# A change to a kernel

A Trainium2 kernel in raw Bass. Each change is traced through the code before it is run; then its result is given, and at the end why.

## The inputs

From the reference program:

~~~python
kernel_name = 'mk_recurrent_d1_jaxref_r8_36ad3b'
~~~

The reference program's inputs, by name, type and shape:

~~~text
L0_attn_X: float32 [2, 1024, 256]
L0_attn_S_n: float32 [2, 256]
L0_attn_W_Q: float32 [256, 256]
L0_attn_hh_b: float32 [256]
L0_attn_gn_weight: float32 [256]
L0_attn_gn_bias: float32 [256]
L0_ffn_Wr: float32 [32, 256]
L0_ffn_br: float32 [32]
L0_ffn_W1: float32 [32, 128, 256]
L0_ffn_W2: float32 [32, 256, 128]
L0_ffn_Ws1: float32 [256, 256]
L0_ffn_Ws2: float32 [256, 256]
~~~

## The kernel

This version passes the check below. Parts that the changes do not touch are left out, as marked.

~~~python
import numpy as np
import concourse.bass as bass
from concourse import mybir
from contextlib import ExitStack
ALU = mybir.AluOpType
ACT = mybir.ActivationFunctionType
AX = mybir.AxisListType
PE_ONLY = [mybir.EngineType.PE]
F32 = mybir.dt.float32
F16 = mybir.dt.float16
I32 = mybir.dt.int32
P = 128
B, T, D = 2, 1024, 256
KC = D // P
E, M = 32, 128
SH = 256
NS = SH // M
N = NS + E
G, EG = 8, E // 8
KG, K = 4, 6
NT = B * T // P
J = 4
NCH = NT // J
# ... lines 24 to 28 left out
DENSE = (4, 2, 0, 0)
BLOCKS = [c for c in range(NCH) if DENSE[c]]
dense_tiles = lambda c: range(c * J, c * J + DENSE[c])
routed_tiles = lambda c: range(c * J + DENSE[c], (c + 1) * J)
ROUTED = [j for c in range(NCH) for j in routed_tiles(c)]
NR = len(ROUTED)
ROUTED_CHUNKS = [c for c in range(NCH) if len(routed_tiles(c))]
seeds_of = lambda b: slice(E * sum(DENSE[c] for c in BLOCKS[:b]), E * sum(DENSE[c] for c in BLOCKS[:b + 1]))
experts_in = lambda c: J // DENSE[c]
first_routed = lambda c: sum(len(routed_tiles(i)) for i in range(c))
PAIRS = NT // 2
TILES = (K * P * NR + E * (P - 1)) // P
# ... lines 41 to 50 left out
HRING = 4
YRING = 9
KRING = 3
# ... lines 54 to 61 stand in the diff
SCALE = 2.5
MARK = 4.0
NONE = -1.0
MAGIC = 0x5F3759DF
RBITS = 10
TURNS = (P * NR + (1 << RBITS) - 1) >> RBITS
# ... lines 68 to 73 left out
def units():
    early = [("dense", BLOCKS[0], u) for u in range(NS)]
    early += [("shared", c, u) for c in ROUTED_CHUNKS for u in range(NS)]
    dense = [("dense", BLOCKS[0], u) for u in range(NS, N)]
    dense += [("dense", c, u) for c in BLOCKS[1:] for u in range(0, N, experts_in(c))]
    out = list(early)
# ... lines 80 to 86 stand in the diff
            return ctx.enter_context(nc.sbuf_tensor(name, shape, dt))
        def bank(name, shape, dt=F32):
            return ctx.enter_context(nc.psum_tensor(name, shape, dt))
        def sem(name):
            return ctx.enter_context(nc.semaphore(name))
        xs = sb("xs", [P, NT, D])
        xn16 = sb("xn16", [P, NT, 2, D], F16)
        xh = sb("xh", [P, 2, KC, NT * P], F16)
        wt = sb("wt", [P, N, 2, WCOLS], F16)
        acc = xs
        sm = xn16[:, :, :, :].rearrange("p j h d -> p j (h d)").bitcast(F32)
# ... lines 98 to 100 left out
        yk = stage[:, 0:KRING * K * D].rearrange("p (n k d) -> p n k d", k=K, d=D)
# ... lines 102 to 104 left out
        hd_of = lambda p: sm[:, p // J * 2 * J + p % J:p // J * 2 * J + p % J + J + 1:J, :]
        cst = sb("cst", [P, 3 * P + NR * K + 1 + E])
        ident = cst[:, 0:P]
        iota = cst[:, 2 * P:3 * P]
        code = cst[:, 3 * P:3 * P + NR * K].rearrange("p (i k) -> p i k", k=K)
        no_place = cst[:, 3 * P + NR * K:3 * P + NR * K + 1]
        incl_at = 3 * P + NR * K + 1
        id16 = sb("id16", [P, P], F16)
        tri16 = sb("tri16", [P, P], F16)
        incl16 = sb("incl16", [E, E], F16)
        iota6 = sb("iota6", [P, P, K], F16)
        ones16 = sb("ones16", [P, P], F16)
        wr_sb = sb("wr_sb", [P, KC, E])
        wrhi = sb("wrhi", [P, KC, E], F16)
        wrlo = sb("wrlo", [P, KC, E], F16)
        br_sb = sb("br_sb", [1, E])
        brhi = sb("brhi", [1, E], F16)
        brlo = sb("brlo", [1, E], F16)
        gate_bc = sb("gate_bc", [P, GRING, CH])
        wqhi = sb("wqhi", [P, KC, D], F16)
        wqlo = sb("wqlo", [P, KC, D], F16)
        hbs = sb("hbs", [P, D])
        gn_sb = sb("gn_sb", [P, 4])
# ... lines 128 to 133 stand in the diff
        vare = sb("vare", [P, NT])
        power = sb("power", [P, J])
        gseed = sb("gseed", [P, sum(DENSE) * E])
        gwork = sb("gwork", [P, sum(DENSE) * E])
        shift = sb("shift", [P, NT])
# ... lines 139 to 157 left out
        gate = sb("gate", [P, NT, E])
        tz = sb("tz", [P, 2, D])
        gt = tz[0:E, :, :].rearrange("e j d -> e (j d)")
# ... lines 161 to 177 left out
        wk = sb("wk", [P, NR, K])
# ... lines 179 to 188 left out
        xb = xgt[:, :].bitcast(F32).rearrange("p (j d) -> p j d", d=D)
# ... lines 190 to 199 left out
        flat_g = flat(0)
        prefix = flat(2)
        x_landed = [sem(f"x_landed{c}") for c in range(NCH)]
# ... lines 203 to 212 left out
        yk_landed = [sem(f"yk_landed{s}") for s in range(KRING)]
        x_again = [sem(f"x_again{c}") for c in range(NCH)]
# ... lines 215 to 222 left out
        xlo_ready = sem("xlo_ready")
# ... lines 224 to 232 left out
        gt_ready = sem("gt_ready")
# ... lines 234 to 255 left out
        shared_out = sem("shared_out")
        y_out = sem("y_out")
        y_act = sem("y_act")
        sum_done = sem("sum_done")
# ... lines 260 to 265 stand in the diff
        hd_ready = sem("hd_ready")
        hsq_ready = sem("hsq_ready")
# ... lines 268 to 276 stand in the diff
        dense_at = [k for k, u in enumerate(UNITS) if u[0] == "dense" and u[2] >= NS]
        dense_no = {k: n for n, k in enumerate(dense_at)}
        def width(k):
            kind, i, u = UNITS[k]
            return P * (len(tiles_of(i)) if kind == "slots" else J if kind == "dense" else J - DENSE[i])
        pairs_of = lambda tiles: [tiles[h:h + 2] for h in range(0, len(tiles), 2)]
        leaves = {}
        for k, (kind, i, u) in enumerate(UNITS):
            if kind == "slots":
                leaves[k] = pairs_of(tiles_of(i))
            elif kind == "shared" and u == NS - 1:
                leaves[k] = pairs_of(routed_tiles(i))
        exits = [(k, h) for k in sorted(leaves) for h in range(len(leaves[k]))]
# ... lines 290 to 302 stand in the diff
        VAR_AT = lambda p: Q_AT(p) + 4
        ROOT_AT = lambda h: VAR_AT(HALF * h + HALF - 1) + 1
        NORM_AT = lambda p: ROOT_AT(p // HALF) + NEWTON + p % HALF
        TURN_AT = lambda p: BIAS_AT(PAIRS - 1) + 1 + 2 * p
# ... lines 307 to 325 stand in the diff
        FINISH = sorted(range(NT), key=sums_at)
        finish_at, after = {}, 0
        for j in FINISH:
            after = finish_at[j] = max(sums_at(j), after + 1)
# ... lines 330 to 338 stand in the diff
        act_relus = lambda k: sum(by_act(i) for i in range(k))
        def wait_relu(engine, k):
            if by_act(k):
                engine.wait_ge(relu_act, act_relus(k + 1))
            else:
                engine.wait_ge(relu_dve, k + 1 - act_relus(k + 1))
        low_by_dve = lambda k: k >= POOL_LOWS
        dve_lows = lambda k: sum(low_by_dve(i) for i in range(k))
        def wait_lo(engine, k):
            if low_by_dve(k):
                engine.wait_ge(lo_dve, dve_lows(k + 1))
            else:
                engine.wait_ge(lo_pool, k + 1 - dve_lows(k + 1))
        def wait_split(engine, s):
            if s < POOL_STEPS:
                engine.wait_ge(wlo_pool, s + 1)
            else:
                engine.wait_ge(wlo_dve, s - POOL_STEPS + 1)
        def wait_y(engine, v):
            if exit_by_act(*slot_exits[v]):
                engine.wait_ge(y_act, y_act_before(v + 1))
            else:
                engine.wait_ge(y_out, v + 1 - y_act_before(v + 1))
        left_at = lambda i: i + (1 if i == LAST else 2)
# ... lines 363 to 368 left out
        def wait_bank(engine, *use):
            n = use_no[use]
            if n < 3:
                engine.wait_ge(shared_out, len(shared_no))
                engine.wait_ge(gt_ready, len(BLOCKS))
            else:
                wait_y(engine, store_no[uses[n - 3]])
        @block.sync
        def _(sp):
# ... lines 378 to 380 left out
            def load_w(s):
                if s >= WRING:
                    wait_split(sp, s - WRING)
                at = s * WSTEP * WCOLS
                sp.dma_start(wst[:, s % WRING, :, :].rearrange("p a w -> p (a w)"), wts[:, at:at + WSTEP * WCOLS])\
                  .then_inc(w_landed[s % WRING], 16)
            def turn_slots(g):
                own = tiles_of(g)
                if g == 0:
                    sp.wait_ge(x_placed, 16 * NR * K)
                    sp.wait_ge(place_ready, 1)
                    sp.wait_ge(wqlo_ready, 1)
                if g >= TRING:
                    sp.wait_ge(l1_done, unit_at[("slots", g - TRING, 0)] + 1)
                sp.dma_start_transpose(xt[:, g % TRING, :, 0:len(own) * P], xtab[own[0] * P:(own[-1] + 1) * P, :])\
                  .then_inc(xt_landed[g % TRING], 16)
            def load_gate(n):
                if n >= GRING:
                    wait_relu(sp, dense_at[n - GRING])
                kind, c, u = UNITS[dense_at[n]]
                w = P * DENSE[c]
                sp.dma_start(gate_bc[:, n % GRING, :].rearrange("p (u w) -> p u w", w=w),
                             gtab[BLOCKS.index(c), u - NS:u - NS + experts_in(c), 0:w].partition_broadcast(P))\
                  .then_inc(g_landed[n % GRING], 16)
            def load_again(c):
# ... lines 406 to 412 stand in the diff
                sp.dma_start(dst, src).then_inc(consts_landed, 16)
            for c in range(1, NCH):
# ... lines 415 to 417 left out
            for dst, src in ((wq_sb[:, :, :], wq), (hbs[:, :], hh_b.partition_broadcast(P)), (gn_sb[:, :], gn),
                             (cos_sb[:, :, :], cos), (sin_sb[:, :, :], sin)):
                sp.dma_start(dst, src).then_inc(branch_landed, 16)
            def store_gates(b):
                sp.wait_ge(gt_ready, b + 1)
                sp.dma_start(gtab[b, :, 0:P * DENSE[BLOCKS[b]]], gt[:, 0:P * DENSE[BLOCKS[b]]]).then_inc(gt_stored, 16)
            sp.wait_ge(zero_ready, 1)
            own_rows = xtab.rearrange("(p n) w -> p (n w)", p=P)
            for n in range(0, TILES, CLEAR):
                sp.dma_start(own_rows[:, n * 2 * D:(n + CLEAR) * 2 * D], zeros).then_inc(x_cleared, 16)
# ... lines 428 to 430 left out
            sp.wait_ge(gt_stored, 16)
# ... lines 432 to 436 left out
            for k in range(EARLY, END + 1):
# ... lines 438 to 441 left out
                if k == GATES_AT + 2:
                    store_gates(1)
                    sp.wait_ge(gt_stored, 16 * len(BLOCKS))
# ... lines 445 to 455 left out
            for s in range(J):
                sp.wait_ge(out_stored[s], 16 * (NT // J))
        @block.gpsimd
        def _(pool):
            def row_rstd(c):
                cols = slice(c * J, (c + 1) * J)
                pool.wait_ge(var_ready, c + 1)
                nc.gpsimd.tensor_tensor(rstd[:, cols], vare[:, cols], power[:, :], ALU.pow).then_inc(root_ready, 1)
            def low_x(c):
                for j in range(c * J, (c + 1) * J):
                    pool.wait_ge(xhi_ready, j + 1)
                    nc.gpsimd.tensor_tensor(xn16[:, j, 1, :], xn[:, j % J, :], xn16[:, j, 0, :], ALU.subtract)\
                      .then_inc(xlo_ready, 1)
# ... lines 469 to 478 left out
            def gate_root(b):
                c = BLOCKS[b]
                pool.wait_ge(gate_ready, b + 1)
                own = gate[:, c * J:c * J + DENSE[c], :].rearrange("p j e -> p (j e)")
# ... lines 483 to 520 left out
            def place_x(i, k):
                nc.gpsimd.indirect_dma_start(xtab, bass.IndirectOffsetOnAxis(slot[:, i, k:k + 1], 0),
                                             xn16[:, ROUTED[i], :, :].rearrange("p h d -> p (h d)"), None)\
                  .then_inc(x_placed, 16)
            def place_y(v):
                own = leaves[slot_exits[v][0]][slot_exits[v][1]]
                wait_y(pool, v)
                for q, a in enumerate(own):
                    nc.gpsimd.indirect_dma_start(ytab, bass.IndirectOffsetOnAxis(place_of[:, a:a + 1], 0),
# ... lines 530 to 546 stand in the diff
            for i in range(NR):
                for k in range(K):
                    place_x(i, k)
            pool.wait_ge(place_ready, 1)
            for v in range(len(slot_exits)):
                place_y(v)
            for s in range(YRING):
                pool.wait_ge(y_stored[s], 16 * sum(len(leaves[k][h]) for k, h in slot_exits[s::YRING]))
# ... lines 555 to 565 stand in the diff
            def normalise(c):
                act.wait_ge(rstd_ready, c + 1)
                for j in range(c * J, (c + 1) * J):
                    if j >= J:
                        act.wait_ge(xlo_ready, j - J + 1)
                    nc.scalar.activation(xn[:, j % J, :], xs[:, j, :], ACT.Identity, scale=rstd[:, j:j + 1],
# ... lines 572 to 575 left out
            def high_x(j):
                act.wait_ge(xn_ready, j + 1)
                nc.scalar.activation(xn16[:, j, 0, :], xn[:, j % J, :], ACT.Copy).then_inc(xhi_ready, 1)
# ... lines 579 to 586 stand in the diff
                    act.wait_ge(picked, c - 1)
                nc.scalar.activation(th[:, c % 2, :, :].rearrange("p j e -> p (j e)"), flat_q[:, 0:J * E], ACT.Tanh,
                                     scale=0.5 / WR_SCALE).then_inc(th_ready, 1)
            def high_w(s):
                act.wait_ge(w_landed[s % WRING], 16 * (s // WRING + 1))
                if s < SCALED:
                    act.wait_ge(w_scaled, s + 1)
                    nc.scalar.activation(wt[:, s * WSTEP:(s + 1) * WSTEP, 0, :], wst[:, s % WRING, :, :], ACT.Copy)\
                      .then_inc(whi_ready, 1)
                elif s < POOL_STEPS:
                    nc.scalar.activation(wst[:, s % WRING, :, :], wst[:, s % WRING, :, :], ACT.Copy, scale=W_SCALE)
                    act.drain()
                    nc.scalar.activation(wt[:, s * WSTEP:(s + 1) * WSTEP, 0, :], wst[:, s % WRING, :, :], ACT.Copy)\
                      .then_inc(whi_ready, 1)
                else:
                    nc.scalar.activation(wt[:, s * WSTEP:(s + 1) * WSTEP, 0, :], wst[:, s % WRING, :, :], ACT.Copy,
                                         scale=W_SCALE).then_inc(whi_ready, 1)
            def copy_gates(b):
                n = DENSE[BLOCKS[b]]
# ... lines 606 to 614 stand in the diff
                    wait_lo(act, k - HP)
                nc.scalar.activation(hf[:, k % HP, 0:width(k)], hp[:, k % HP, 0:width(k)], ACT.Relu).then_inc(relu_act, 1)
            def square(k):
                gated = k in dense_no
                wait_relu(act, k)
                nc.scalar.activation(hf[:, k % HP, 0:width(k)], hf[:, k % HP, 0:width(k)], ACT.Square,
                                     scale=W_SCALE ** (-0.5 if gated else -1.0))
            def high(k):
                act.drain()
                nc.scalar.activation(hhi[:, k % HRING, 0:width(k)], hf[:, k % HP, 0:width(k)], ACT.Copy)\
                  .then_inc(hi_done, 1)
            def leave_shared(k):
                for h, own in enumerate(leaves[k]):
                    act.wait_ge(l2_done, exit_no[k, h] + 1)
                    nc.scalar.activation(acc[:, own[0]:own[-1] + 1, :], rot[:, shared_bank(h), 0:len(own), :], ACT.Copy,
                                         scale=1.0 / W_SCALE).then_inc(shared_out, 1)
            def leave_slots(k, h):
                own, v = leaves[k][h], store_no[k, h]
# ... lines 633 to 635 left out
                nc.scalar.activation(ysb[:, v % YRING, 0:len(own), :], rot[:, bank_of[k, h], 0:len(own), :], ACT.Copy).then_inc(y_act, 1)
            def leave_sum(c):
                for h, own in enumerate(pairs_of(dense_tiles(c))):
# ... lines 639 to 652 stand in the diff
            nc.scalar.activation(brhi[:, :], br_sb[:, :], ACT.Copy, scale=WR_SCALE)
            nc.scalar.activation(wrhi[:, :, :], wr_sb[:, :, :], ACT.Copy, scale=WR_SCALE).then_inc(consts_ready, 1)
            nc.scalar.activation(tri16[:, :], cst[:, P:2 * P], ACT.Copy)
            nc.scalar.activation(incl16[:, :], cst[0:E, incl_at:incl_at + E], ACT.Copy)
            nc.scalar.activation(iota6[:, :, :], iota.unsqueeze(2).broadcast_to([P, P, K]), ACT.Copy).then_inc(consts_ready, 1)
            def early(k):
# ... lines 659 to 670 left out
            early(0)
# ... lines 672 to 674 left out
            early(1)
# ... lines 676 to 678 left out
            for k in range(2, EARLY):
                early(k)
                if k - 2 in leaves:
# ... lines 682 to 685 left out
                if k == 6:
                    act.wait_ge(branch_landed, 16 * 5)
                    nc.scalar.activation(wqhi[:, :, :], wq_sb[:, :, :], ACT.Copy, scale=WQ_SCALE).then_inc(wq_ready, 1)
            for k in range(EARLY, END):
# ... lines 690 to 696 left out
                if k - 2 in leaves and UNITS[k - 2][0] == "shared":
# ... lines 698 to 701 left out
                    for b in range(1, len(BLOCKS)):
                        copy_gates(b)
# ... lines 704 to 709 stand in the diff
                for p in pairs_at(k, MEAN_AT):
                    act.wait_ge(hd_ready, p + 1)
                    nc.scalar.activation(hh[:, :, :], hd_of(p), ACT.Square).then_inc(hsq_ready, 1)
                for p in pairs_at(k, SM_AT):
                    act.wait_ge(st_ready, p + 1)
                    for ch in range(KC):
                        op = nc.scalar.activation(sm[:, p // J * 2 * J + ch * J + p % J, :],
                                                  bp[:, ch, :], ACT.Identity,
                                                  scale=gn_sb[:, ch:ch + 1], bias=gn_sb[:, 2 + ch:3 + ch])
                    op.then_inc(sm_ready, 1)
# ... lines 720 to 725 stand in the diff
        def _(pe):
            def transpose_x(i):
                if i >= 2:
                    pe.wait_ge(xh_ready, i - 1)
                for q in range(2):
                    j = 2 * i + q
                    pe.wait_ge(xlo_ready, j + 1)
                    for half in range(2):
                        for kc in range(KC):
                            mm = nc.tensor.transpose(turned(i % 2)[:, q, half * KC + kc, :],
                                                     xn16[:, j, half, kc * P:(kc + 1) * P], id16[:, :])
                mm.then_inc(xt_ready, 1)
            def router(c):
                pe.wait_ge(xh_ready, 2 * c + 2)
                if c > 0:
# ... lines 741 to 747 stand in the diff
                        nc.tensor.matmul(o, own[:, 0, kc, :], wrlo[:, kc, :], start=False, stop=False)
                        nc.tensor.matmul(o, own[:, 1, kc, :], wrhi[:, kc, :], start=False, stop=False)
                        mm = nc.tensor.matmul(o, own[:, 0, kc, :], wrhi[:, kc, :], start=False, stop=(kc == KC - 1))
                mm.then_inc(logits_ready, 1)
            def turn_gates(b):
                pe.wait_ge(groot_ready, b + 1)
                if b > 0:
                    pe.wait_ge(eoff_ready, 1)
                    pe.wait_ge(gt_ready, b)
                for q in range(DENSE[BLOCKS[b]]):
                    mm = nc.tensor.transpose(flat_g[0:E, q * P:(q + 1) * P], root[:, q, :], ident)
                mm.then_inc(gt_turned, 1)
            def count_before(c):
                n0, n1 = first_routed(c), first_routed(c + 1)
                pe.wait_ge(selm_ready, ROUTED_CHUNKS.index(c) + 1)
# ... lines 763 to 770 left out
            def count():
                pe.wait_ge(th_ready, NCH)
# ... lines 773 to 780 left out
            def experts():
                pe.wait_ge(gt_ready, 1)
# ... lines 783 to 785 left out
            def place(tiles):
                for i in tiles:
                    pe.wait_ge(one_ready, i + 1)
                    for k in range(K):
                        mm = nc.tensor.matmul(flat_q[:, 0:TILES], one_b[:, i % OHRING, :, k], one_a[:, i % OHRING, k, 0:TILES],
                                              start=(i == 0 and k == 0), stop=(i == NR - 1 and k == K - 1),
                                              skip_group_check=True)
                    mm.then_inc(one_used, 1)
            weights = wt[:, :, :, :].rearrange("p n h w -> p (n h w)")
            W2 = D
            LO = WCOLS
            at = {}
            def first(k):
# ... lines 799 to 801 left out
                if kind == "slots":
# ... lines 803 to 806 left out
                    at[k] = nc.values_load_multi_w_load_instructions(
                        eoff[0:1, tiles[0]:tiles[0] + len(tiles)], engines=PE_ONLY, min_val=NS * WOFF,
                        max_val=(N - 1) * WOFF,
                        skip_runtime_bounds_check_because="the vector engine holds it between these")[1]
                    for q, a in enumerate(tiles):
                        pe.wait_ge(xt_landed[i % TRING], 16 * (i // TRING + 1))
                        o = hp[:, k % HP, q * P:(q + 1) * P]
                        for kc in range(KC):
                            hi = weights[:, bass.ds(at[k][q] + kc * M, M)]
                            lo = weights[:, bass.ds(at[k][q] + (LO + kc * M), M)]
                            nc.tensor.matmul(o, hi, xt[:, i % TRING, kc, q * P:(q + 1) * P], start=(kc == 0), stop=False)
                            nc.tensor.matmul(o, hi, xt[:, i % TRING, KC + kc, q * P:(q + 1) * P], start=False, stop=False)
                            mm = nc.tensor.matmul(o, lo, xt[:, i % TRING, kc, q * P:(q + 1) * P], start=False, stop=(kc == KC - 1))
                else:
                    wait_split(pe, u // WSTEP)
                    own = slice(0, DENSE[i]) if kind == "dense" else slice(DENSE[i], J)
                    experts = range(u, u + (experts_in(i) if kind == "dense" else 1))
                    w = width(k) // len(experts)
                    for n, e in enumerate(experts):
# ... lines 826 to 832 stand in the diff
                mm.then_inc(l1_done, 1)
            def second_slots(k, h):
                own = leaves[k][h]
                wait_lo(pe, k)
                wait_bank(pe, k, h)
                for q, a in enumerate(own):
                    o = rot[:, bank_of[k, h], q, :]
                    s = a - tiles_of(UNITS[k][1])[0]
                    cols = slice(s * P, (s + 1) * P)
                    hi = weights[:, bass.ds(at[k][s] + W2, D)]
                    lo = weights[:, bass.ds(at[k][s] + (LO + W2), D)]
                    nc.tensor.matmul(o, hhi[:, k % HRING, cols], hi, start=True, stop=False, skip_group_check=True)
                    nc.tensor.matmul(o, hlo[:, k % HRING, cols], hi, start=False, stop=False, skip_group_check=True)
                    mm = nc.tensor.matmul(o, hhi[:, k % HRING, cols], lo, start=False, stop=True, skip_group_check=True)
# ... lines 847 to 853 stand in the diff
                        pe.wait_ge(shared_out, before[-1] + 1)
                    elif h == 1:
                        pe.wait_ge(eoff_ready, 1)
                    for q in range(len(own)):
# ... lines 858 to 864 stand in the diff
                            mm = nc.tensor.matmul(o, hhi[:, s, hcols], lo, start=False, stop=(u == NS - 1),
                                                  skip_group_check=True)
                    mm.then_inc(l2_done, 1)
            def second_dense(k):
                kind, c, u = UNITS[k]
                wait_lo(pe, k)
                if u == 0 and c != BLOCKS[0]:
                    pe.wait_ge(sum_out, sum(1 for i, h in sums if i < c))
                w = P * DENSE[c]
                for n in range(experts_in(c)):
                    e = u + n
# ... lines 876 to 882 stand in the diff
                        mm = nc.tensor.matmul(o, hhi[:, k % HRING, hcols], lo, start=False, stop=(e == N - 1),
                                              skip_group_check=True)
# ... lines 885 to 890 stand in the diff
                else:
# ... lines 892 to 900 stand in the diff
                                              skip_group_check=True)
                mm.then_inc(q_ready, 1)
            def turn_branch(p):
                pe.wait_ge(hnorm_ready, p + 1)
                if p > 0:
                    pe.wait_ge(sm_ready, p)
                else:
                    pe.wait_ge(hpre_ready, PAIRS)
                for ch in range(KC):
                    for half in range(2):
                        mm = nc.tensor.transpose(bp[:, ch, half * P:(half + 1) * P], hd_of(p)[:, half, ch * P:(ch + 1) * P], ident)
# ... lines 912 to 914 left out
            for c in range(NCH):
# ... lines 916 to 920 left out
            for k in range(2, NU + 3):
# ... lines 922 to 929 left out
                    count()
                if k == 6:
# ... lines 932 to 938 stand in the diff
                if 2 <= k < NU:
                    first(k)
                before = UNITS[k - 2][0] if 2 <= k < NU + 2 else ""
                if k >= 3 and UNITS[k - 3][0] == "dense":
                    second_dense(k - 3)
                if before == "shared" and k - 2 in leaves:
                    second_shared(k - 2)
                for i in leaving(k):
                    if i != LAST:
                        second_slots(i, 0)
# ... lines 949 to 954 stand in the diff
                    turn_branch(p)
        @block.vector
        def _(dve):
            def spread(c):
# ... lines 959 to 966 left out
                cols = slice(c * J, (c + 1) * J)
                nc.vector.tensor_scalar(vare[:, cols], mv[:, cols, 1], 1e-5, None, ALU.add).then_inc(var_ready, 1)
            def shifts(c):
                cols = slice(c * J, (c + 1) * J)
                dve.wait_ge(root_ready, c + 1)
                nc.vector.scalar_tensor_tensor(shift[:, cols], mv[:, cols, 0], -1.0, rstd[:, cols], ALU.mult, ALU.mult)\
                  .then_inc(rstd_ready, 1)
            def pick(c):
                dve.wait_ge(th_ready, c + 1)
                dve.drain()
                nc.vector.tensor_scalar(ss[:, :, :], th[:, c % 2, :, :], 0.5, 0.5, ALU.mult, ALU.add)
# ... lines 978 to 1012 left out
            def weigh(c):
                own = gate[:, c * J:(c + 1) * J, :]
# ... lines 1015 to 1023 left out
                if c in BLOCKS:
                    cols = seeds_of(BLOCKS.index(c))
# ... lines 1026 to 1029 left out
                    nc.vector.tensor_scalar(gseed[:, cols].bitcast(I32), gwork[:, cols].bitcast(I32), -1.0, float(MAGIC),
                                            ALU.mult, ALU.add).then_inc(gate_ready, 1)
# ... lines 1032 to 1043 left out
            def rotate(p):
                dve.wait_ge(q_ready, p + 1)
                part = p % J
# ... lines 1047 to 1054 left out
            def add_bias(p):
# ... lines 1056 to 1060 left out
                nc.vector.scalar_tensor_tensor(hpre[:, :, ROPE:D], bp[:, :, ROPE:D], 0.0, bias(ROPE, D),
                                               ALU.max, ALU.add).then_inc(hpre_ready, 1)
            def group_mean(p):
# ... lines 1064 to 1066 left out
                if p == 0:
                    dve.wait_ge(x_placed, 16 * NR * K)
                nc.vector.scalar_tensor_tensor(grouped(hd_of(p)), per_group(gmean), -1.0 / GW, grouped(hh),
                                               ALU.mult, ALU.add).then_inc(hd_ready, 1)
# ... lines 1071 to 1073 left out
            def group_root(step):
                dve.drain()
                if step == 0:
                    nc.vector.tensor_scalar(gvar, gvar, 1.0 / GW, 1e-5, ALU.mult, ALU.add)
# ... lines 1078 to 1080 left out
                    nc.vector.tensor_scalar(grstd.bitcast(I32), ghalf, -1.0, float(MAGIC), ALU.mult, ALU.add)
                else:
# ... lines 1083 to 1086 left out
                    nc.vector.scalar_tensor_tensor(grstd, gnewt, 1.5, grstd, ALU.add, ALU.mult)
# ... lines 1088 to 1091 left out
            def slot_gates(i):
                n = min(2, NR - i)
                j = ROUTED[i]
                e = eq[:, 0:n, :, :]
                nc.vector.tensor_tensor(e, dest[:, i:i + n, :].unsqueeze(2).broadcast_to([P, n, K, E]),
                                        top_s[:, i:i + n, 0:K].unsqueeze(3).broadcast_to([P, n, K, E]), ALU.is_equal)
# ... lines 1098 to 1104 stand in the diff
                w = width(k)
                o, z = hf[:, k % HP, 0:w], hp[:, k % HP, 0:w]
                if k in dense_no:
# ... lines 1108 to 1117 left out
            def leave_slots(k, h):
                own, v = leaves[k][h], store_no[k, h]
                dve.wait_ge(l2_done, exit_no[k, h] + 1)
                if v >= YRING:
                    dve.wait_ge(y_stored[v % YRING], 32 * (v // YRING))
# ... lines 1123 to 1138 stand in the diff
                if i >= OHRING:
                    dve.wait_ge(one_used, i - OHRING + 1)
# ... lines 1141 to 1147 left out
            def read_places():
                dve.wait_ge(one_used, NR)
# ... lines 1150 to 1152 left out
                nc.vector.tensor_scalar(spare, iota[:, 0:TILES], no_place, None, ALU.add)
                dve.drain()
                nc.vector.scalar_tensor_tensor(spare, flat_q[:, 0:TILES], 0.0, spare, ALU.is_equal, ALU.mult)
                nc.vector.scalar_tensor_tensor(number, number, float(SPAN), which, ALU.mult, ALU.add)
                dve.drain()
                nc.vector.scalar_tensor_tensor(place_of[:, :], number, float(-F32_EXP0), spare, ALU.add, ALU.add)\
                  .then_inc(place_ready, 1)
            def gate_root(step):
                c = BLOCKS[1]
                own = gate[:, c * J:c * J + DENSE[c], :].rearrange("p j e -> p (j e)")
# ... lines 1163 to 1212 left out
            nc.vector.tensor_scalar(slot[:, :, :], top_s[:, :, 0:K], -1.0, None, ALU.add).then_inc(slot_ready, 1)
# ... lines 1214 to 1222 left out
            nc.vector.tensor_scalar(eoff[:, :], eoff[:, :], float(NS * WOFF), None, ALU.add).then_inc(eoff_ready, 1)
# ... lines 1224 to 1233 left out
            for k in range(EARLY, END):
# ... lines 1235 to 1258 left out
                for i in range(0, NR, 2):
# ... lines 1260 to 1263 left out
                for p in pairs_at(k, ROT_AT):
                    rotate(p)
                for p in pairs_at(k, BIAS_AT):
                    add_bias(p)
                for p in pairs_at(k, MEAN_AT):
# ... lines 1269 to 1273 left out
                        group_root(k - ROOT_AT(h) + 1)
                for p in pairs_at(k, VAR_AT):
# ... lines 1276 to 1283 stand in the diff
    from concourse.bass_utils import run_bass_kernel_spmd
    arr = lambda a: np.asarray(a)
# ... lines 1286 to 1288 left out
    w1 = w1.reshape(N, M, KC, P).transpose(3, 0, 2, 1).reshape(P, N, D)
# ... lines 1290 to 1295 left out
    token = P * np.arange(NR)[None, :, None] + rows[:, None, None]
    exponent = K * (token >> RBITS) + np.arange(K)[None, None, :] - EXP0
    code = (1 + (token & (1 << RBITS) - 1) / (1 << RBITS)) * 2.0 ** exponent
    consts = np.concatenate([
        np.eye(P), rows[:, None] < rows[None, :], np.tile(rows, (P, 1)), code.reshape(P, NR * K),
# ... lines 1301 to 1303 left out
    gn = np.concatenate([arr(L0_attn_gn_weight).reshape(KC, P).T, arr(L0_attn_gn_bias).reshape(KC, P).T], axis=1)
    arrays = {
        "x": flat(arr(L0_attn_X).reshape(NT, P, D)),
# ... lines 1307 to 1325 left out
~~~

## The check

Each version is built for the chip and then run in the instruction-level simulator with its race detector on. The run must end, and the outputs must be finite and agree with the reference within bounds. A version can fail by a data race, a semaphore race, a deadlock, NaN or inf, wrong values, a read of memory that it has not written, or a refusal by the build. The simulator fills memory that was never written with NaN and refuses most reads of bytes that still belong to an earlier tile.

## Change 1, to the kernel above

~~~diff
--- before.py
+++ after.py
@@ -54,8 +54,8 @@
 OHRING = 4
 CLEAR = 7
 GRING = 3
-LEAD = 27
-ADDS = 4
+LEAD = 30
+AMONG = (5, 8, 11, 14, 17, 20)
 W_SCALE = 64.0
 WQ_SCALE = 256.0
 WR_SCALE = 64.0
@@ -80,7 +80,9 @@
     out += dense[:LEAD]
     for g in range(GROUPS):
         out.append(("slots", g, 0))
-    return out + dense[LEAD:], len(early)
+        if g in AMONG:
+            out.append(dense[LEAD + AMONG.index(g)])
+    return out + dense[LEAD + len(AMONG):], len(early)
 def build(nc, x, wts, wr, br, wq, hh_b, gn, cos, sin, consts, out, xtab, ytab, gtab):
     with ExitStack() as ctx:
         def sb(name, shape, dt=F32):
@@ -128,6 +130,7 @@
         cos_sb = sb("cos_sb", [P, T // P, ROPE])
         sin_sb = sb("sin_sb", [P, T // P, ROPE])
         xn = sb("xn", [P, J, D])
+        xq = xn[:, :, :].rearrange("p j d -> p (j d)").bitcast(F16).rearrange("p (b g n) -> p b g n", b=2, g=2 * KC)
         stats = sb("stats", [P, NT, 6])
         mv = sb("mv", [P, NT, 2])
         rstd = sb("rstd", [P, NT])
@@ -260,6 +263,7 @@
         sum_out = sem("sum_out")
         wq_ready = sem("wq_ready")
         wqlo_ready = sem("wqlo_ready")
+        xq_ready = sem("xq_ready")
         q_ready = sem("q_ready")
         hpre_ready = sem("hpre_ready")
         hh_ready = sem("hh_ready")
@@ -268,9 +272,13 @@
         hnorm_ready = sem("hnorm_ready")
         st_ready = sem("st_ready")
         sm_ready = sem("sm_ready")
-        yk_used = sem("yk_used")
+        yk_weighed = sem("yk_weighed")
+        yk_dve = sem("yk_dve")
+        yk_pool = sem("yk_pool")
+        wk_ready = sem("wk_ready")
         tz_ready = sem("tz_ready")
-        rows_ready = sem("rows_ready")
+        rows_dve = sem("rows_dve")
+        rows_pool = sem("rows_pool")
         UNITS, EARLY = units()
         NU = len(UNITS)
         unit_at = {u: k for k, u in enumerate(UNITS)}
@@ -290,13 +298,13 @@
         exit_no = {kh: n for n, kh in enumerate(exits)}
         slot_exits = [kh for kh in exits if UNITS[kh[0]][0] == "slots"]
         store_no = {kh: v for v, kh in enumerate(slot_exits)}
-        exit_by_act = lambda k, h: h == 1 and UNITS[k][1] % 2 == 1 and len(leaves[k]) > 1
+        exit_by_act = lambda k, h: h == 1
         y_act_before = lambda v: sum(exit_by_act(*kh) for kh in slot_exits[:v])
         shared_bank = lambda h: 1 + h
         shared_no = {kh: v for v, kh in enumerate(kh for kh in exits if kh not in store_no)}
         sums = [(c, h) for c in BLOCKS for h in range(len(pairs_of(dense_tiles(c))))]
         last_of = {c: unit_at[("dense", c, N - experts_in(c))] for c in BLOCKS}
-        Q_AT = lambda p: EARLY + LEAD + 3 * p
+        Q_AT = lambda p: EARLY + LEAD - 4 + 3 * p
         ROT_AT = lambda p: Q_AT(p) + 1
         BIAS_AT = lambda p: Q_AT(p) + 2
         MEAN_AT = lambda p: Q_AT(p) + 3
@@ -307,19 +315,24 @@
         SM_AT = lambda p: TURN_AT(p) + 1
         WK_AT = lambda i: EARLY + LEAD + 3 + i
         HOT_AT = lambda i: EARLY + 1 + 2 * i
-        HOT_END = HOT_AT(NR - 1) + 2
+        PLACE_AT = lambda i: HOT_AT(i) + 2
+        HOT_END = PLACE_AT(NR - 1) + 1
         GROOT_AT = lambda n: EARLY + 10 + 2 * n
         GATES_AT = GROOT_AT(NEWTON) + 1
         assert HOT_END < Q_AT(0) and GATES_AT + 3 < EARLY + LEAD
         assert SM_AT(PAIRS - 1) < NU and ROOT_AT(0) + NEWTON - 1 <= VAR_AT(HALF)
         assert all(TURN_AT(p) > NORM_AT(p) for p in range(PAIRS))
         LAST = unit_at[("slots", GROUPS - 1, 0)]
-        ADD_AT = LAST + 8
-        adds_by = lambda k: max(0, min(NR * K, ADDS * (k - ADD_AT + 1)))
+        ADD_AT = LAST + 6
+        TILE_AT = lambda i: ADD_AT + i // 2 * 2
+        by_pool = lambda i: i % 2 == 1
+        dve_tiles = lambda i: sum(not by_pool(n) for n in range(i))
+        pool_tiles = lambda i: sum(by_pool(n) for n in range(i))
+        steps_of = lambda i, k: range((k - TILE_AT(i)) * K // 2, (k - TILE_AT(i) + 1) * K // 2) if 0 <= k - TILE_AT(i) < 2 else ()
         def sums_at(j):
             pair = j // (2 * J) * J + j % J
             if j in ROUTED:
-                whole = ADD_AT + (K * (ROUTED.index(j) + 1) + ADDS - 1) // ADDS
+                whole = TILE_AT(ROUTED.index(j)) + 2
             else:
                 whole = last_of[j // J] + 4
             return max(whole, SM_AT(pair) + 1)
@@ -330,9 +343,21 @@
         finishing = lambda k: [j for j in FINISH if finish_at[j] == k]
         END = after + 2
         AGAIN = sorted(range(NCH), key=lambda c: min(finish_at[j] for j in range(c * J, (c + 1) * J)))
+        finish_by_pool = lambda j: j not in ROUTED or by_pool(ROUTED.index(j))
+        pool_rows = lambda f: sum(finish_by_pool(j) for j in FINISH[:f])
+        def wait_rows(engine, f):
+            if finish_by_pool(FINISH[f]):
+                engine.wait_ge(rows_pool, pool_rows(f + 1))
+            else:
+                engine.wait_ge(rows_dve, f + 1 - pool_rows(f + 1))
+        def wait_added(engine, i):
+            if by_pool(i):
+                engine.wait_ge(yk_pool, pool_tiles(i + 1))
+            else:
+                engine.wait_ge(yk_dve, dve_tiles(i + 1))
         block = ctx.enter_context(nc.Block())
         pairs_at = lambda k, at: [p for p in range(PAIRS) if at(p) == k]
-        by_quad = lambda a: a[:, :, :, :].rearrange("p h k (c r jj) -> p h k c r jj", c=NCH, jj=J)
+        by_tiles = xh[:, :, :, :].rearrange("p h k (c jj r) -> p h k c jj r", c=NCH, jj=J)
         x_chunk = lambda a, c: a[c * J:(c + 1) * J].rearrange("n p d -> (n p) d").rearrange("(r jj) d -> r jj d", jj=J)
         x_tile = lambda a, j: a.rearrange("n p d -> (n p) d").rearrange("(c r jj) d -> c jj r d", c=NCH, jj=J)[j // J, j % J]
         by_act = lambda k: k < EARLY or UNITS[k][0] == "slots"
@@ -406,7 +431,7 @@
                 sp.wait_ge(l1_done, LAST + 1)
                 sp.dma_start(xb[:, c * J:(c + 1) * J, :], x_chunk(x, c)).then_inc(x_again[c], 16)
             def store_out(f):
-                sp.wait_ge(rows_ready, f + 1)
+                wait_rows(sp, f)
                 sp.dma_start(x_tile(out, FINISH[f]), xb[:, FINISH[f], :]).then_inc(out_stored[f % J], 16)
             load_x(0)
             for dst, src in ((cst[:, :], consts), (wr_sb[:, :, :], wr), (br_sb[:, :], br)):
@@ -530,17 +555,26 @@
                                                  ysb[:, v % YRING, q, :], None).then_inc(y_stored[v % YRING], 16)
             def load_results(i):
                 if i >= KRING:
-                    pool.wait_ge(yk_used, K * (i - KRING + 1))
+                    wait_added(pool, i - KRING)
                 turn, first = i * P >> RBITS, i * P & (1 << RBITS) - 1
                 rows = ytab[0:PLACES, :].rearrange("(r m) d -> r m d", m=SPAN)[first:first + P, K * turn:K * (turn + 1), :]
                 nc.gpsimd.dma_start(yk[:, i % KRING, :, :], rows).then_inc(yk_landed[i % KRING], 16)
+            def add_weighed(i):
+                j, own = ROUTED[i], yk[:, i % KRING, :, :]
+                pool.wait_ge(yk_weighed, K * pool_tiles(i + 1))
+                nc.gpsimd.tensor_tensor(own[:, 0:3, :], own[:, 0:3, :], own[:, 3:6, :], ALU.add)
+                pool.drain()
+                nc.gpsimd.tensor_tensor(acc[:, j, :], acc[:, j, :], own[:, 0, :], ALU.add)
+                nc.gpsimd.tensor_tensor(own[:, 1, :], own[:, 1, :], own[:, 2, :], ALU.add)
+                pool.drain()
+                nc.gpsimd.tensor_tensor(acc[:, j, :], acc[:, j, :], own[:, 1, :], ALU.add).then_inc(yk_pool, 1)
             def finish(j):
                 pool.wait_ge(tz_ready, FINISH.index(j) + 1)
                 pool.wait_ge(sm_ready, j // (2 * J) * J + j % J + 1)
                 nc.gpsimd.tensor_tensor(acc[:, j, :], tz[:, FINISH.index(j) % 2, :], sm[:, j, :], ALU.mult)
                 pool.drain()
                 pool.wait_ge(x_again[j // J], 16)
-                nc.gpsimd.tensor_tensor(xb[:, j, :], acc[:, j, :], xb[:, j, :], ALU.add).then_inc(rows_ready, 1)
+                nc.gpsimd.tensor_tensor(xb[:, j, :], acc[:, j, :], xb[:, j, :], ALU.add).then_inc(rows_pool, 1)
             pool.wait_ge(xlo_ready, NT)
             pool.wait_ge(slot_ready, 1)
             pool.wait_ge(x_cleared, 16 * (TILES // CLEAR))
@@ -555,11 +589,14 @@
             for i in range(KRING):
                 load_results(i)
             for k in range(LAST, END):
-                for i in range(adds_by(k - 1) // K, adds_by(k) // K):
-                    if i + KRING < NR:
-                        load_results(i + KRING)
+                for i in range(NR):
+                    if k == TILE_AT(i) + 1 and by_pool(i):
+                        add_weighed(i)
+                for i in range(KRING, NR):
+                    if k == TILE_AT(i - KRING) + 1:
+                        load_results(i)
                 for j in FINISH:
-                    if max(finish_at[j] + 1, LAST) == k:
+                    if max(finish_at[j] + 1, LAST) == k and finish_by_pool(j):
                         finish(j)
         @block.scalar
         def _(act):
@@ -579,8 +616,15 @@
             def copy_x(c):
                 for i in (2 * c, 2 * c + 1):
                     act.wait_ge(xt_ready, i + 1)
-                    own = by_quad(xh)[:, :, :, c, :, 2 * (i % 2):2 * (i % 2) + 2].rearrange("p h k r t -> p t (h k) r")
+                    own = xh[:, :, :, 2 * i * P:(2 * i + 2) * P].rearrange("p h k (t r) -> p t (h k) r", t=2)
                     nc.scalar.activation(own, turned(i % 2), ACT.Copy).then_inc(xh_ready, 1)
+            def order_x(p):
+                if p >= 2:
+                    act.wait_ge(q_ready, p - 1)
+                c, part = divmod(p, 2)
+                own = by_tiles[:, :, :, c, :, part * P // 2:(part + 1) * P // 2].rearrange("p h k jj r -> p (h k) r jj")
+                nc.scalar.activation(xq[:, p % 2, :, :].rearrange("p g (r jj) -> p g r jj", jj=J), own, ACT.Copy)\
+                  .then_inc(xq_ready, 1)
             def tanh_z(c):
                 act.wait_ge(logits_ready, c + 1)
                 if c >= 2:
@@ -606,9 +650,7 @@
                 act.wait_ge(gt_turned, b + 1)
                 if b > 0:
                     act.wait_ge(gt_stored, 16 * b)
-                nc.scalar.activation(gt[:, 0:n * P].rearrange("e (r j) -> e j r", j=n),
-                                     flat_g[0:E, 0:n * P].rearrange("e (j r) -> e j r", j=n), ACT.Copy)\
-                  .then_inc(gt_ready, 1)
+                nc.scalar.activation(gt[:, 0:n * P], flat_g[0:E, 0:n * P], ACT.Copy).then_inc(gt_ready, 1)
             def relu(k):
                 act.wait_ge(l1_done, k + 1)
                 if k >= HP:
@@ -639,14 +681,20 @@
                     act.wait_ge(sum_done, BLOCKS.index(c) + 1)
                     nc.scalar.activation(acc[:, own[0]:own[-1] + 1, :], dp[:, h, 0:len(own), :], ACT.Copy,
                                          scale=1.0 / W_SCALE).then_inc(sum_out, 1)
+            def weigh_result(i, k):
+                if k == 0:
+                    act.wait_ge(yk_landed[i % KRING], 16 * (i // KRING + 1))
+                    act.wait_ge(wk_ready, i // 2 + 1)
+                nc.scalar.activation(yk[:, i % KRING, k, :], yk[:, i % KRING, k, :], ACT.Copy, scale=wk[:, i, k:k + 1])\
+                  .then_inc(yk_weighed, 1)
             def silu_sum(j):
                 f = FINISH.index(j)
                 if j in ROUTED:
-                    act.wait_ge(yk_used, K * (ROUTED.index(j) + 1))
+                    wait_added(act, ROUTED.index(j))
                 else:
                     act.wait_ge(sum_out, 1 + max(n for n, (c, h) in enumerate(sums) if c == j // J))
                 if f >= 2:
-                    act.wait_ge(rows_ready, f - 1)
+                    wait_rows(act, f - 2)
                 nc.scalar.activation(tz[:, f % 2, :], acc[:, j, :], ACT.Silu).then_inc(tz_ready, 1)
             act.wait_ge(consts_landed, 16 * 3)
             nc.scalar.activation(id16[:, :], ident, ACT.Copy)
@@ -704,6 +752,10 @@
                 for i in leaving(k):
                     if exit_by_act(i, 1):
                         leave_slots(i, 1)
+                for p in pairs_at(k + 2, Q_AT):
+                    if p == 0:
+                        act.wait_ge(xlo_ready, NT)
+                    order_x(p)
                 for p in pairs_at(k, BIAS_AT):
                     act.wait_ge(hpre_ready, p + 1)
                     nc.scalar.activation(hh[:, :, :], hpre[:, :, :], ACT.Tanh, scale=1.0 / WQ_SCALE).then_inc(hh_ready, 1)
@@ -720,6 +772,10 @@
                 for c in BLOCKS:
                     if k == last_of[c] + 3:
                         leave_sum(c)
+                for i in range(NR):
+                    if by_pool(i):
+                        for n in steps_of(i, k):
+                            weigh_result(i, n)
                 for j in finishing(k):
                     silu_sum(j)
         @block.tensor
@@ -741,7 +797,7 @@
                     pe.wait_ge(th_ready, c)
                 for q in range(J):
                     o = flat_q[:, q * E:(q + 1) * E]
-                    own = by_quad(xh)[:, :, :, c, :, q]
+                    own = by_tiles[:, :, :, c, q, :]
                     nc.tensor.matmul(o, ones16[0:1, :], brhi[:, :], start=True, stop=False)
                     nc.tensor.matmul(o, ones16[0:1, :], brlo[:, :], start=False, stop=False)
                     for kc in range(KC):
@@ -826,7 +882,7 @@
                         o = hp[:, k % HP, n * w:(n + 1) * w]
                         for kc in range(KC):
                             hi, lo = wt[:, e, 0, kc * M:(kc + 1) * M], wt[:, e, 1, kc * M:(kc + 1) * M]
-                            xhi, xlo = by_quad(xh)[:, 0, kc, i, :, own], by_quad(xh)[:, 1, kc, i, :, own]
+                            xhi, xlo = by_tiles[:, 0, kc, i, own, :], by_tiles[:, 1, kc, i, own, :]
                             nc.tensor.matmul(o, hi, xhi, start=(kc == 0), stop=False)
                             nc.tensor.matmul(o, hi, xlo, start=False, stop=False)
                             mm = nc.tensor.matmul(o, lo, xhi, start=False, stop=(kc == KC - 1))
@@ -847,7 +903,6 @@
                 mm.then_inc(l2_done, 1)
             def second_shared(k):
                 wait_lo(pe, k)
-                n = J - DENSE[UNITS[k][1]]
                 for h, own in enumerate(leaves[k]):
                     before = [v for (i, b), v in shared_no.items() if b == h and v < shared_no[k, h]]
                     if before:
@@ -858,7 +913,7 @@
                         o = rot[:, shared_bank(h), q, :]
                         for u in range(NS):
                             s = (k - 1 + u) % HRING
-                            hcols = slice(2 * h + q, n * P, n)
+                            hcols = slice((2 * h + q) * P, (2 * h + q + 1) * P)
                             hi, lo = wt[:, u, 0, W2:W2 + D], wt[:, u, 1, W2:W2 + D]
                             nc.tensor.matmul(o, hhi[:, s, hcols], hi, start=(u == 0), stop=False, skip_group_check=True)
                             nc.tensor.matmul(o, hlo[:, s, hcols], hi, start=False, stop=False, skip_group_check=True)
@@ -876,7 +931,7 @@
                     hi, lo = wt[:, e, 0, W2:W2 + D], wt[:, e, 1, W2:W2 + D]
                     for q in range(DENSE[c]):
                         o = dp[:, q // 2, q % 2, :]
-                        hcols = slice(n * w + q, (n + 1) * w, DENSE[c])
+                        hcols = slice(n * w + q * P, n * w + (q + 1) * P)
                         nc.tensor.matmul(o, hhi[:, k % HRING, hcols], hi, start=(e == 0 and q % 2 == 0), stop=False,
                                          skip_group_check=True)
                         nc.tensor.matmul(o, hlo[:, k % HRING, hcols], hi, start=False, stop=False, skip_group_check=True)
@@ -885,6 +940,7 @@
                 if k == last_of[c]:
                     mm.then_inc(sum_done, 1)
             def queries(p):
+                pe.wait_ge(xq_ready, p + 1)
                 if p == 0:
                     pe.wait_ge(wqlo_ready, 1)
                     pe.wait_ge(place_ready, 1)
@@ -892,9 +948,9 @@
                     pe.wait_ge(hpre_ready, p)
                 for half in range(2):
                     o = bp[:, half, :]
-                    cols = slice((2 * p + half) * P, (2 * p + half + 1) * P)
+                    cols = slice(half * P, (half + 1) * P)
                     for kc in range(KC):
-                        hi, lo = xh[:, 0, kc, cols], xh[:, 1, kc, cols]
+                        hi, lo = xq[:, p % 2, kc, cols], xq[:, p % 2, KC + kc, cols]
                         nc.tensor.matmul(o, hi, wqhi[:, kc, :], start=(kc == 0), stop=False, skip_group_check=True)
                         nc.tensor.matmul(o, hi, wqlo[:, kc, :], start=False, stop=False, skip_group_check=True)
                         mm = nc.tensor.matmul(o, lo, wqhi[:, kc, :], start=False, stop=(kc == KC - 1),
@@ -932,7 +988,6 @@
                     bases()
                 if k == 7:
                     experts()
-                place([i for i in range(NR) if HOT_AT(i) + 1 == k])
                 if k == GATES_AT + 1:
                     for b in range(1, len(BLOCKS)):
                         turn_gates(b)
@@ -949,6 +1004,7 @@
                 for i in leaving(k):
                     for h in range(i != LAST, len(leaves[i])):
                         second_slots(i, h)
+                place([i for i in range(NR) if PLACE_AT(i) == k])
                 for p in pairs_at(k, Q_AT):
                     queries(p)
                 for p in pairs_at(k, TURN_AT):
@@ -1098,7 +1154,7 @@
                 dve.drain()
                 nc.vector.tensor_tensor(e, e, gate[:, j:j + n, :].unsqueeze(2).broadcast_to([P, n, K, E]), ALU.mult)
                 dve.drain()
-                nc.vector.tensor_reduce(wk[:, i:i + n, :], e, AX.X, ALU.add)
+                nc.vector.tensor_reduce(wk[:, i:i + n, :], e, AX.X, ALU.add).then_inc(wk_ready, 1)
             def relu(k):
                 dve.wait_ge(l1_done, k + 1)
                 wait_lo(dve, k - HP)
@@ -1123,16 +1179,23 @@
                 elif v == 0:
                     dve.wait_ge(wlo_pool, POOL_STEPS)
                 nc.vector.tensor_copy(ysb[:, v % YRING, 0:len(own), :], rot[:, bank_of[k, h], 0:len(own), :]).then_inc(y_out, 1)
-            def add(n):
-                i, k = n // K, n % K
+            def add(i, k):
                 j = ROUTED[i]
                 if k == 0:
                     dve.wait_ge(yk_landed[i % KRING], 16 * (i // KRING + 1))
-                if n == 0:
-                    dve.wait_ge(shared_out, len(shared_no))
-                nc.vector.scalar_tensor_tensor(acc[:, j, :], yk[:, i % KRING, k, :], wk[:, i, k:k + 1],
-                                               acc[:, j, :], ALU.mult, ALU.add).then_inc(yk_used, 1)
-                dve.drain()
+                op = nc.vector.scalar_tensor_tensor(acc[:, j, :], yk[:, i % KRING, k, :], wk[:, i, k:k + 1],
+                                                    acc[:, j, :], ALU.mult, ALU.add)
+                if k == K - 1:
+                    op.then_inc(yk_dve, 1)
+                dve.drain()
+            def finish(j):
+                f = FINISH.index(j)
+                dve.wait_ge(tz_ready, f + 1)
+                dve.wait_ge(sm_ready, j // (2 * J) * J + j % J + 1)
+                nc.vector.tensor_tensor(acc[:, j, :], tz[:, f % 2, :], sm[:, j, :], ALU.mult)
+                dve.drain()
+                dve.wait_ge(x_again[j // J], 16)
+                nc.vector.tensor_tensor(xb[:, j, :], acc[:, j, :], xb[:, j, :], ALU.add).then_inc(rows_dve, 1)
             def one_hot(i):
                 if i == 0:
                     dve.wait_ge(x_cleared, 16 * (TILES // CLEAR))
@@ -1276,8 +1339,15 @@
                     group_var(p)
                 for p in pairs_at(k, NORM_AT):
                     group_norm(p)
-                for n in range(adds_by(k - 1), adds_by(k)):
-                    add(n)
+                if k == ADD_AT:
+                    dve.wait_ge(shared_out, len(shared_no))
+                for i in range(NR):
+                    if not by_pool(i):
+                        for n in steps_of(i, k):
+                            add(i, n)
+                for j in finishing(k - 1):
+                    if not finish_by_pool(j):
+                        finish(j)
 def kernel(L0_attn_X, L0_attn_S_n, L0_attn_W_Q, L0_attn_hh_b, L0_attn_gn_weight, L0_attn_gn_bias,
            L0_ffn_Wr, L0_ffn_br, L0_ffn_W1, L0_ffn_W2, L0_ffn_Ws1, L0_ffn_Ws2):
     import concourse.bacc as bacc
~~~

### Trace

1. The hunks, in order.
 - Constants: `LEAD` goes 27→30, `AMONG` is new, `ADDS` is gone.
 - `units()`: six dense units are interleaved among the slots units.
 - `xq`: an fp16 view over `xn`.
 - Semaphores: `xq_ready`, `yk_weighed`, `yk_dve`, `yk_pool`, `wk_ready`, `rows_dve`, `rows_pool` replace `yk_used` and `rows_ready`.
 - `exit_by_act` becomes `h == 1`. `Q_AT` starts at EARLY+LEAD-4. `PLACE_AT`, `TILE_AT` and `ADD_AT = LAST + 6` are set.
 - `finish_by_pool`, `wait_rows`, `wait_added` are new. `by_tiles` replaces `by_quad`.
 - `store_out` uses `wait_rows`. Pool gains `add_weighed`, and its loop changes.
 - Act: `copy_x`, `order_x`, `copy_gates`, `weigh_result`, `silu_sum`.
 - PE: `router`, `first`, `second_shared`, `second_dense`, `queries`, and `place` moved.
 - Vector: `wk_ready`, `add`, `finish`, and the loop tail.

2. Sizes. NT=16, J=4, NCH=4, DENSE=(4,2,0,0), so NR=2+4+4=10. TILES=(6·128·10+32·127)//128=91. The dense list holds 32 units of block 0 (u=2..33) and 17 of block 1, 49 in all. `AMONG` reaches 20, so at least 21 groups are needed, and `y_stored` waits of 32 per use point to two-tile exits, two per group. With four tiles a group there are 23 groups (0..22), the last with 3 tiles. `tiles_of` itself is left out. The rest counts units from EARLY.

3. Layout. Does `xh` in tile order agree everywhere? `copy_x` writes columns 2i·P..(2i+2)·P as (t r), and `by_tiles` reads (c jj r). Gates are now `flat_g[0:E, 0:n*P]` in (j r) order, `first` streams `own, :` as (jj r), and `second_dense` cuts `n*w + q*P`. For chunk 1, shared width is 256 and `(2h+q)*P` gives 0 and 128. All the orders match, so this closes.

4. `xq`. `xn` has 1024 fp32 per partition, hence 2048 fp16 = 2·4·256. `order_x(p)` takes part·64..+64 rows by 4 jj = 256 columns, the same (r jj) order that `queries` used through `cols`. Is a reader of `xn` still live? `if p == 0: act.wait_ge(xlo_ready, NT)` covers Pool's reads, and Act's own reads feed `xhi_ready`, on which each `xlo_ready` depends. Reuse: `order_x(2)` waits `q_ready` 1, the end of `queries(0)`. `queries(p)` waits `xq_ready` p+1. Closed.

5. `place` at HOT_AT+2: i=0 at 3, i=9 at 21, and HOT_END=22 < Q_AT(0)=26. `one_hot(4)` waits `one_used` 1, produced at PE iteration 3, before HOT_AT(4)=9. Closed.

6. Results. Tile 0 goes to Vector at 64 and 65 (if LAST=58, below). Odd tiles go to Act `weigh_result`, then Pool `add_weighed` after `yk_weighed` reaches 6·`pool_tiles(i+1)`: 6 for tile 1, 30 for tile 9. Vector increments `wk_ready` once per pair, and Act waits i//2+1, at most 5. `load_results(3)` waits `yk_dve` 1, and `load_results(4)` waits `yk_pool` 1, issued after `add_weighed(1)` in the same iteration. `add_weighed` uses drains between dependent additions; all operands are in SBUF, which GpSimd may access. Closed.

7. Unit positions. Slots group g stands at 30+g+(number of `AMONG` members below g). Group 5 is at 35, with dense[30] at 36. Group 8 is at 39, with dense[31], the last of block 0, at 40. Group 20 is at 55, dense[35] at 56, group 21 at 57, group 22 at 58. So LAST=58. In the version before, LAST was 27+22=49.

8. Finish positions. Q_AT(7)=26+21=47, BIAS_AT(7)=49, `TURN_AT(p)` = 50+2p, `SM_AT(p)` = 51+2p. For j=0..3 the pair is j, and `whole = last_of + 4` = 44, so `sums_at` = 52, 54, 56, 58. Routed tiles start at TILE_AT(0)+2=66, and tiles 4 and 5 wait for the last unit, 71+4=75. FINISH therefore begins 0, 1, 2, 3, with `finish_at` 52, 54, 56, 58. In the version before, `SM_AT(0)+1` was 53, beyond LAST=49; now three of them fall before LAST.

9. Does Act depend on Pool before LAST? `silu_sum(j)` holds `if f >= 2: wait_rows(act, f - 2)`. At Act iteration 56, f=2 (j=2), it waits on FINISH[0]=0. Tile 0 is not in ROUTED, so `finish_by_pool(0)` is true and the wait is `rows_pool >= 1`. The only increment of `rows_pool` is at the end of Pool's `finish(j)`. f=0 and f=1 pass, since they have no such wait.

10. When can Pool run `finish(0)`? Its loop is `for k in range(LAST, END)` and the test is `max(finish_at[j] + 1, LAST) == k`, thus k=58, the first trip. In program order before that loop stand `for v in range(len(slot_exits)): place_y(v)`, and then `pool.wait_ge(y_stored[s], ...)` for every ring slot. `place_y(v)` begins with `wait_y(pool, v)`. So Pool needs every slots exit, groups 20, 21 and 22 included, before it can finish tile 0.

11. Who produces those exits? `exit_by_act = lambda k, h: h == 1`, so every second pair leaves on Act and increments `y_act`. With `left_at(i) = i + 2`, or +1 for LAST, group 20 leaves at 57, and groups 21 and 22 at 59. The Act loop issues `leave_slots(i, 1)` under `for i in leaving(k)`. The body of `leaving` is left out; `left_at` is printed. These lie at Act iterations 57 and 59, after the `silu_sum` of iteration 56. The Trainium skill states that ScalarE's queue is strict FIFO, so Act cannot pass its blocked wait.

12. Could the cycle be opened? The relus of slots units also belong to Act (`by_act`), so groups 21 and 22 cannot even be computed by another engine. Pool cannot skip `place_y`, since its own stream is in order, and no other engine increments `rows_pool`. Would a different group count help? If groups held fewer tiles, LAST would be later and the cycle stays. In the version before, the earliest `silu_sum` sat at 53, after the last slots exit at LAST+1=50, so this ring did not exist.

13. Forecast. The layout, `xq` and weighted-addition paths close. The stall is certain on every schedule: Act at iteration 56 waits for `rows_pool` 1, Pool waits for `y_act` counts that Act issues only at 57 and 59, and neither has another source. The simulator should stop with the engines waiting on each other.

Verdict before the run: it deadlocks (chance of passing: 4 in 100).

### Result

The version deadlocked.

~~~text
DeadlockException: Deadlock detected!
simulate(): machine quiescent with 15 timeline(s) still parked — deadlock:
  Core 0: PL waits for ACT, ACT waits for PL.
  Core 0: PL is stuck at I-867 (RegisterMove, just before kernel.py:554): y_act (Sem185) is 20 and must be >= 21. ACT I-1690 (Activation, kernel.py:678) would add 1, but comes 8 instructions after I-1679, where ACT is stuck; 2 more instructions would add to it.
  Core 0: ACT is stuck at I-1679 (Activation, kernel.py:698): rows_pool (Sem205) is 0 and must be >= 1. PL I-914 (TensorTensor, kernel.py:577) would add 1, but comes 28 instructions after I-867, where PL is stuck; 10 more instructions would add to it.
  Core 0: DVE is stuck at I-8941 (TensorScalarPtr, kernel.py:1172): hi_done (Sem179) is 65 and must be >= 66. ACT I-1687 (Activation, kernel.py:666) would add 1, but comes 6 instructions after I-1679, where ACT is stuck; 14 mor
~~~

## Trying a fix

Steps 8 to 12 found it. The message is their cycle: Act lacks `rows_pool` 1, Pool has `y_act` 20 of 21, and DVE's `hi_done` 65 of 66, in the cut line, trails Act. `sums_at` must hold finishes behind `LAST`; `LAST + 4` is the old distance, 53 against 49.

~~~diff
--- before.py
+++ after.py
@@ -336,5 +336,5 @@
             else:
                 whole = last_of[j // J] + 4
-            return max(whole, SM_AT(pair) + 1)
+            return max(whole, SM_AT(pair) + 1, LAST + 4)
         FINISH = sorted(range(NT), key=sums_at)
         finish_at, after = {}, 0
~~~

Tiles 0 to 3 now finish at 62 to 65, after Act's last slots exit at 59. Pool's `finish(0)` at 63 precedes Act's wait at 64. The first routed tile stays at 66, so `END` is unchanged. The left-out placing of `store_out` and `load_again` likely follows `finish_at` or `LAST`, and the old distance suits either. The weighed additions and Vector's `finish` have not yet run, so a hidden race there is the main risk. Chance of passing: 82 in 100.

The patched version passed the check.

The run confirms that the cycle is gone and that the weighed additions and both `finish` paths pass; it was not run on a chip. The try's "the old distance, 53 against 49" is false: `last_of` was 54 there, so the first finish was at 58. The old distance was 9, so `LAST + 4` does not restore it. By the printed order of Act's loop, `LAST + 1` would clear the exits too (not run). Given up: `silu_sum` for tiles 0 to 3 beside the last slots units. The try rested on the left-out placing of `store_out` and `load_again`, which it guessed.

## Why change 1 failed

The deciding rule is the program order of each engine: Act cannot reach a later increment past a blocked wait. The Trainium skill's PSUM page calls the ScalarE and GpSimdE queues strict FIFO, and its hang page names unsatisfiable semaphore waits as a cause, so a chip would hang too (not run). Before the change, the earliest `silu_sum` at 58 came after the last slots exit at 50, which kept its wait, then on `rows_ready`, out of such a cycle.

The trace in hindsight. The forecast was right, by the real cause; steps 9 to 11 decided it. One number is false: step 12 puts the earlier version's first `silu_sum` at 53, which is only `SM_AT(0) + 1`; there `dense[31]` stood at 54, so `whole`, being `last_of + 4`, made it 58. The try took over the same 53. The conclusion of step 12, that the ring did not exist before, stands.

Recounted and agreeing: LAST 58, 49 dense units, `finish_at` 52/54/56/58, and the last slots exit at 50 before. The four-tile groups in step 2 were inferred, with `tiles_of` left out; `y_act` 20 with three adders to come makes 23 and supports them. Step 11 relied on `left_at` with `leaving` unprinted; the message's order, I-1690 after I-1679, supports it. The 11 adders to `rows_pool` match six dense tiles plus five odd routed ones. The layout and `xq` closings are supported by the patched version, which keeps them and passes.

To carry over. When a change moves a wait earlier or an increment later in an engine's stream, list what the producing engine must pass before it can meet the wait, through any further engines, and check that none of that needs an increment issued later on the waiting engine's in-order stream.
